# A change to a kernel

A Trainium2 kernel in raw Bass. Each change is traced through the code before it is run; then its result is given, and at the end why.

## The inputs

From the reference program:

~~~python
kernel_name = 'mk_seq_postln_d1_jaxref_r4_233e1b'
_drawn_inputs = setup_inputs
def setup_inputs(seed: int=0):
    np.random.seed(seed)
    _w = jnp.asarray
    def _L0_attn_setup():
        import jax, jax.numpy as jnp
        import numpy as np
        D_MODEL = 512
        HEADS = 16
        HEAD_DIM = D_MODEL // HEADS
        key = jax.random.key(seed)
        k1, k2, k3 = jax.random.split(key, 3)
        B, S = (1, 512)
        x = jax.random.normal(k1, (B, S, D_MODEL), dtype=jnp.float32)
        Wqkv_w = jax.random.normal(k2, (D_MODEL + 2 * HEAD_DIM, D_MODEL), dtype=jnp.float32) * D_MODEL ** (-0.5)
        Wqkv_b = jnp.zeros((D_MODEL + 2 * HEAD_DIM,), dtype=jnp.float32)
        out_w = jax.random.normal(k3, (D_MODEL, D_MODEL), dtype=jnp.float32) * D_MODEL ** (-0.5)
        out_b = jnp.zeros((D_MODEL,), dtype=jnp.float32)
        return {'x': x, 'Wqkv_w': Wqkv_w, 'Wqkv_b': Wqkv_b, 'out_w': out_w, 'out_b': out_b}
    _L0_attn_in = _L0_attn_setup()
    def _L0_ffn_setup():
        import jax, jax.numpy as jnp
        import numpy as np
        B, S, D, E, FF, TOPK = (4, 512, 512, 8, 128, 2)
        key = jax.random.key(seed)
        k0, k1, k2, k3, k4 = jax.random.split(key, 5)
        x = jax.random.normal(k0, (B, S, D), dtype=jnp.float32)
        router_w = jax.random.normal(k1, (E, D), dtype=jnp.float32) * 0.02
        w1 = jax.random.normal(k2, (E, D, FF), dtype=jnp.float32) * 0.02
        w2 = jax.random.normal(k3, (E, FF, D), dtype=jnp.float32) * 0.02
        w3 = jax.random.normal(k4, (E, D, FF), dtype=jnp.float32) * 0.02
        return {'x': x, 'router_w': router_w, 'w1': w1, 'w2': w2, 'w3': w3}
    _L0_ffn_in = _L0_ffn_setup()
    _d = {'L0_attn_x': _L0_attn_in['x'], 'L0_attn_Wqkv_w': _L0_attn_in['Wqkv_w'], 'L0_attn_Wqkv_b': _L0_attn_in['Wqkv_b'], 'L0_attn_out_w': _L0_attn_in['out_w'], 'L0_attn_out_b': _L0_attn_in['out_b'], 'L0_ffn_router_w': _L0_ffn_in['router_w'], 'L0_ffn_w1': _L0_ffn_in['w1'], 'L0_ffn_w2': _L0_ffn_in['w2'], 'L0_ffn_w3': _L0_ffn_in['w3']}
    _x0 = _d['L0_attn_x']
    _d['L0_attn_x'] = jax.random.normal(jax.random.fold_in(jax.random.key(seed), 1), (2, 2048, 512), dtype=_x0.dtype)
    del _x0
    return _d
def setup_inputs(seed=0):
    import zlib
    import numpy as np
    out = dict(_drawn_inputs(seed))
    spreads = {'L0_attn_Wqkv_b': (0.0, 0.1), 'L0_attn_out_b': (0.0, 0.1)}
    factors = {'L0_ffn_router_w': 3.723, 'L0_ffn_w1': 3.29, 'L0_ffn_w2': 3.215, 'L0_ffn_w3': 3.214}
    for name, (base, spread) in spreads.items():
        noise = np.random.default_rng([zlib.crc32(name.encode()), seed]).standard_normal(out[name].shape)
        drawn = base * np.exp(spread * noise) if base else spread * noise
        out[name] = jnp.asarray(drawn.astype(out[name].dtype))
    for name, factor in factors.items():
        out[name] = (out[name] * factor).astype(out[name].dtype)
    return out
~~~

## The kernel

This version passes the check below. Parts that the changes do not touch are left out, as marked.

~~~python
from contextlib import ExitStack, nullcontext
import concourse.bass as bass
from concourse import mybir
F32, F32R, BF16, U32 = mybir.dt.float32, mybir.dt.float32r, mybir.dt.bfloat16, mybir.dt.uint32
ACT, ALU, AX = mybir.ActivationFunctionType, mybir.AluOpType, mybir.AxisListType.X
P = 128
B, S, D = 2, 2048, 512
H, HD = 16, 32
E, FF = 8, 128
EPS = 1e-5
SCALE = HD ** -0.5
BT = 512
NG = S // BT
DC = D // P
TB = BT // P
NQ = S // P
HC = P // HD
HJ = H // HC
W = H * P
HW = W // 2
PAIR = 2 * P
NP = 5
LAG = 2
CLAG = 2
DLAG = 4
DLAG0 = 3
BOUND = 60.0
BOUND_KV = 1e9
EARLY, LATE = range(5), range(5, E)
VCOLS = 1344
TILES = [(q, k) for q in range(NQ) for k in [q] + list(range(q))]
FIRST = [TILES.index((q, q)) for q in range(NQ)]
LAST = [FIRST[q] + q for q in range(NQ)]
NT = len(TILES)
ADDS = NT - NQ
PV_ORDER = [t for q in range(NQ) for t in
            ([FIRST[q] + 1, FIRST[q]] + list(range(FIRST[q] + 2, LAST[q] + 1)) if q % TB
             else range(FIRST[q], LAST[q] + 1))]
def denominators_at(t):
    return [q for q in range(NQ) if LAST[q] + (DLAG0 if q < TB else DLAG) == t]
def adds_until(t):
    return t - TILES[t][0] if t != FIRST[TILES[t][0]] else t - TILES[t][0] + 1
CHUNKS = [[(c, min(BT, (q + 1) * P - c)) for c in range(0, (q + 1) * P, BT)] for q in range(NQ)]
BLOCK_MAXIMA = [sum(H * len(CHUNKS[q]) for q in range(TB * g, TB * (g + 1))) for g in range(NG)]
def build(nc, xT, x, wqkvT, bq, bvk, owT, ob, rT, w1, w2, w3, out):
    ctx = ExitStack()
    with ctx:
        def sb(name, shape, dt=F32):
            return ctx.enter_context(nc.sbuf_tensor(name, shape, dt))
        def sem(name):
            return ctx.enter_context(nc.semaphore(name))
        wq_hi = sb("wq_hi", [P, DC, D + 2 * HD], F32R)
        wq_lo = sb("wq_lo", [P, DC, D + 2 * HD], F32R)
        ow_hi = sb("ow_hi", [P, DC, D], F32R)
        ow_lo = sb("ow_lo", [P, DC, D], F32R)
        rT_sb = sb("rT_sb", [P, DC, HD])
        fold_sel = sb("fold_sel", [P, E])
        w1_sb = sb("w1_sb", [P, E, DC, FF], BF16)
        w3_sb = sb("w3_sb", [P, E, DC, FF], BF16)
        w2_sb = sb("w2_sb", [P, E, D], BF16)
        bq_sb = sb("bq_sb", [P, DC])
        bvk_sb = sb("bvk_sb", [2 * HD, 1])
        ob_sb = sb("ob_sb", [P, D])
        ident = sb("ident", [P, P])
        ones = sb("ones", [P, HD])
        iota8 = sb("iota8", [P, E])
        mhalf = sb("mhalf", [P, TB])
        pick = sb("pick", [P, E], F32R)
        q_hi = sb("q_hi", [P, HJ, BT], F32R)
        q_lo = sb("q_lo", [P, HJ, BT], F32R)
        k_st = sb("k_st", [P, S], F32R)
        v_sb = sb("v_sb", [P, NQ, HD])
        q_st = [sb(f"q_st{i}", [P, H, PAIR], F32R) for i in range(2)]
        prob = [sb(f"prob{i}", [P, W]) for i in range(NP)]
        psum_k = [sb(f"psum_k{i}", [P, W]) for i in range(2)]
        rden = sb("rden", [P, BT])
        ctxn = sb("ctxn", [P, HJ, BT])
        head_pick = sb("head_pick", [P, HC], BF16)
        ones_b = sb("ones_b", [HD, 1], BF16)
        norms = sb("norms", [P, 2])
        top_norms = sb("top_norms", [P, 2])
        kv_top = sb("kv_top", [P, 1])
        verdict = sb("verdict", [P, 3])
        no_shift = sb("no_shift", [P, 1], mybir.dt.int32)
        causal_min = sb("causal_min", [P, P])
        chunk_max = sb("chunk_max", [P, NG])
        row_max = sb("row_max", [P, TB, H])
        minus_max = sb("minus_max", [P, TB, H])
        res = [sb(f"res{i}", [P, TB, D]) for i in range(2)]
        stats = sb("stats", [P, TB, 6])
        mv = sb("mv", [P, TB, 2])
        rstd = sb("rstd", [P, TB])
        rsc = sb("rsc", [P, TB, E])
        top8 = sb("top8", [P, TB, E])
        tidx = sb("tidx", [P, TB, E], U32)
        tix = sb("tix", [P, TB, 2])
        dtop = sb("dtop", [P, TB])
        etop = sb("etop", [P, TB])
        den2 = sb("den2", [P, TB])
        wtop = sb("wtop", [P, TB, 2])
        g01 = sb("g01", [P, TB, 2, E])
        gate = sb("gate", [P, TB, E])
        ghl = sb("ghl", [P, TB, 2 * E])
        gT = sb("gT", [P, BT], F32R)
        pick_f = prob[1][:, 0:E]
        x1T = prob[0][:, :].rearrange("p (c t) -> p c t", c=DC)
        hT = psum_k[0][:, :].bitcast(BF16).rearrange("p (e t) -> p e t", e=E)
        silu = [prob[1][:, i * BT:(i + 1) * BT] for i in range(4)]
        prod = [prob[2][:, i * BT:(i + 1) * BT] for i in range(4)]
        rpart = rden
        x1Tb = prob[3][:, 0:DC * BT // 2].bitcast(BF16).rearrange("p (c t) -> p c t", c=DC)
        squares = psum_k[1][:, 0:HJ * BT // 2].bitcast(BF16).rearrange("p (j t) -> p j t", j=HJ)
        squares_kv = psum_k[1][0:HD, HJ * BT // 2:(HJ + 2) * BT // 2].bitcast(BF16).rearrange("p (n t) -> p n t", n=2)
        vT_sb = psum_k[1][0:HD, (HJ + 2) * BT // 2:(HJ + 4) * BT // 2]
        xT_raw = [res[i][:, :, :].rearrange("p t d -> p (t d)").rearrange("p (c t) -> p c t", c=DC) for i in range(2)]
        stack_rows = q_st[0][:, :, :].rearrange("p h n -> p (h n)").rearrange("p (n c t) -> p n c t", n=2, c=DC)
        xT_hi, xT_lo = stack_rows[:, 0], stack_rows[:, 1]
        wq_raw = [prob[2 + c // 2][:, (c % 2) * (D + 2 * HD):(c % 2 + 1) * (D + 2 * HD)] for c in range(DC)]
        ow_raw = psum_k[0][:, :].rearrange("p (c e) -> p c e", c=DC)
        ctx_hi, ctx_lo = q_hi, q_lo
        sc = ctx.enter_context(nc.psum_tensor("sc", [P, 3, 2, 512], F32))
        LOW = [sc[:, i // 2, i % 2, :] for i in range(6)]
        top = [ctx.enter_context(nc.psum_tensor(f"bank{i}", [P, 512], F32)) for i in (6, 7)]
        first_in = [sem(f"first_in{c}") for c in range(DC)]
        biases_in = sem("biases_in")
        first_high = sem("first_high")
        first_low = sem("first_low")
        ow_high = sem("ow_high")
        ow_low = sem("ow_low")
        weights_in = sem("weights_in")
        experts_in = sem("experts_in")
        const_step = sem("const_step")
        consts_ready = sem("consts_ready")
        pick_ready = sem("pick_ready")
        rT_cleared = sem("rT_cleared")
        xT_in = sem("xT_in")
        res_in = [sem(f"res_in{i}") for i in range(2)]
# ... lines 138 to 191 left out
        max_scored = sem("max_scored")
        max_read = sem("max_read")
        max_step = sem("max_step")
        max_ready = sem("max_ready")
        waited_apart = sem("waited_apart")
        GAIN = {
# ... lines 198 to 214 left out
        def count(b, s, n):
            assert n > 0, (s, n)
            return b * GAIN[s] + n
        def if_more(eng, b, g):
            return eng.If(b < B - 1) if g + 1 == NG else nullcontext()
        def gate_bank(e):
            return top[(e + 1) % 2]
        def q_bank(g, j):
            return LOW[j - 2] if g == 0 and j >= 2 else top[j % 2][:, :]
        def free_slot(g):
            return (2 * FIRST[TB * (g + 1) % NQ] + 2) % 3
        def early_down(g):
            return free_slot(g) == 5 % 3
        def down_bank(g, t):
            return LOW[2 * free_slot(g) + t] if t < 2 else top[t - 2][:, :]
        block = ctx.enter_context(nc.Block())
        @block.sync
        def _(sp):
            for c in range(DC):
                sp.dma_start(xT_raw[0][:, c, :], xT[0, c * P:(c + 1) * P, 0:BT]).then_inc(first_in[c], 16)
            def load_x(seq, g):
                sp.dma_start(res[g % 2][:, :, :], x[seq, (g % NG) * BT:(g % NG + 1) * BT, :]
                             .rearrange("(t p) d -> p t d", p=P)).then_inc(res_in[g % 2], 16)
            def stack_queries(b, g):
                sp.wait_ge(low_out, count(b, low_out, 5 * (g + 1)))
                for half in range(2):
                    for c in range(HC):
                        for part in range(4):
                            src = (q_hi, q_hi, q_lo, q_lo)[part]
                            sp.dma_start(
                                q_st[half][part * HD:(part + 1) * HD, c * HJ:(c + 1) * HJ, :].bitcast(F32),
                                src[c * HD:(c + 1) * HD, :, half * PAIR:(half + 1) * PAIR].bitcast(F32),
                            ).then_inc(stack_in[half][c], 16)
            sp.wait_ge(first_low, 2 * DC)
            load_x(0, 0)
            stack_queries(0, 0)
            with sp.Fori(0, B) as b:
                def sequence_of(g):
                    return b if g < NG else nc.s_assert_within(
                        b + 1, 1, B - 1, skip_runtime_bounds_check_because="if_more is around it")
                def load_xT(g):
                    sp.dma_start(xT_raw[g % 2], xT[sequence_of(g), :, (g % NG) * BT:(g % NG + 1) * BT]
                                 .rearrange("(c p) t -> p c t", p=P)).then_inc(xT_in, 16)
                def store(g):
                    for t in range(TB):
                        sp.wait_ge(out_ready, count(b, out_ready, TB * g + t + 1))
                        sp.sem_inc(waited_apart, 1)
                        row = g * BT + t * P
                        sp.dma_start(out[b, row:row + P, :], res[g % 2][:, t, :]).then_inc(stored[g % 2], 16)
                for g in range(NG):
                    if g:
                        store(g - 1)
                    with if_more(sp, b, g):
                        if g:
                            sp.wait_ge(stored[(g + 1) % 2], count(b, stored[(g + 1) % 2], 16 * TB * ((g + 1) // 2)))
                            sp.sem_inc(waited_apart, 1)
                        load_xT(g + 1)
                        sp.wait_ge(xT_low, count(b, xT_low, g + 1))
                        sp.sem_inc(waited_apart, 1)
                        load_x(sequence_of(g + 1), g + 1)
                        stack_queries(b, g + 1)
                store(NG - 1)
                sp.wait_ge(stored[(NG - 1) % 2], count(b, stored[(NG - 1) % 2], GAIN[stored[(NG - 1) % 2]]))
                sp.sem_inc(waited_apart, 1)
            sp.wait_ge(stored[0], B * GAIN[stored[0]])
            sp.wait_ge(stored[1], B * GAIN[stored[1]])
        @block.gpsimd
        def _(pool):
            steps = [0]
            def step(ins):
                steps[0] += 1
                ins.then_inc(const_step, 1)
                pool.wait_ge(const_step, steps[0])
            nc.gpsimd.memset(rT_sb[:, :, :], 0.0).then_inc(rT_cleared, 1)
            step(nc.gpsimd.memset(ident[:, :], 0.0))
            step(nc.gpsimd.affine_select(out=ident[:, :], in_=ident[:, :], compare_op=ALU.not_equal, fill=1.0,
                                         base=0, pattern=[[-1, P]], channel_multiplier=1))
            step(nc.gpsimd.memset(pick_f, 0.0))
            for off in (0, E):
                step(nc.gpsimd.affine_select(out=pick_f, in_=pick_f, compare_op=ALU.not_equal,
                                             fill=1.0, base=-off, pattern=[[-1, E]],
                                             channel_multiplier=1))
            for e in range(E):
                step(nc.gpsimd.memset(iota8[:, e:e + 1], float(e)))
            step(nc.gpsimd.memset(ones[:, :], 1.0))
            step(nc.gpsimd.memset(ones_b[:, :], 1.0))
            step(nc.gpsimd.memset(kv_top[:, :], 0.0))
            step(nc.gpsimd.memset(head_pick[:, :], 1.0))
            step(nc.gpsimd.affine_select(out=head_pick[:, :], in_=head_pick[:, :], compare_op=ALU.is_ge, fill=0.0,
                                         base=0, pattern=[[-HD, HC]], channel_multiplier=1))
            step(nc.gpsimd.affine_select(out=head_pick[:, :], in_=head_pick[:, :], compare_op=ALU.is_ge, fill=0.0,
                                         base=HD - 1, pattern=[[HD, HC]], channel_multiplier=-1))
            step(nc.gpsimd.memset(causal_min[:, :], 3e38))
            step(nc.gpsimd.affine_select(out=causal_min[:, :], in_=causal_min[:, :], compare_op=ALU.is_ge,
                                         fill=-3e38, base=0, pattern=[[-1, P]], channel_multiplier=1))
            step(nc.gpsimd.memset(mhalf[:, :], -0.5))
            step(nc.gpsimd.memset(ghl[:, :, :], 0.0))
            step(nc.gpsimd.memset(fold_sel[:, :], 0.0))
            for c in range(HC):
                step(nc.gpsimd.affine_select(out=fold_sel[:, :], in_=fold_sel[:, :], compare_op=ALU.not_equal,
                                             fill=1.0, base=-c * HD, pattern=[[-1, E]], channel_multiplier=1))
            nc.gpsimd.memset(rden[:, :], 0.0).then_inc(consts_ready, 1)
            pool.wait_ge(first_in[DC - 1], 2 * 16)
            for dst, src in ((w1_sb, w1), (w3_sb, w3)):
                for c in range(DC):
                    pool.dma_start(dst[:, :, c, :], src[:, c * P:(c + 1) * P, :].rearrange("e p f -> p e f")).then_inc(experts_in, 16)
            pool.dma_start(w2_sb[:, :, :], w2.rearrange("e f d -> f e d")).then_inc(experts_in, 16)
            def top_of_norms(b, g):
                pool.wait_ge(norms_ready, count(b, norms_ready, g + 1))
                pool.sem_inc(waited_apart, 1)
                nc.gpsimd.partition_all_reduce(top_norms[:, :], norms[:, :], P,
                                               bass.bass_isa.ReduceOp.max).then_inc(top_ready, 1)
            top_of_norms(0, 0)
            pool.wait_ge(weights_in, 3 * 16)
            with pool.Fori(0, B) as b:
                def mask(q):
                    t = FIRST[q]
                    for half in range(2):
                        pool.wait_ge(exped, count(b, exped, 2 * t + half + 1))
                        pool.sem_inc(waited_apart, 1)
                        tile = prob[t % NP][:, half * HW:(half + 1) * HW].rearrange("p (h q) -> p h q", h=H // 2)
                        nc.gpsimd.affine_select(out=tile, in_=tile, compare_op=ALU.is_ge, fill=0.0, base=0,
                                                pattern=[[0, H // 2], [1, P]], channel_multiplier=-1).then_inc(masked, 1)
                def add(t):
                    q, _ = TILES[t]
                    acc, cols = psum_k[q % 2], slice(VCOLS, W)
                    pool.wait_ge(exped, count(b, exped, 2 * (t + 1)))
                    first = prob[(t - 1) % NP] if t - 1 == FIRST[q] else acc
                    if t - 1 == FIRST[q]:
                        pool.wait_ge(masked, count(b, masked, 2 * (q + 1)))
                        if q >= 3:
                            pool.wait_ge(summed, count(b, summed, q - 1))
                    else:
                        pool.wait_ge(add_g, count(b, add_g, adds_until(t) - 1))
                    nc.gpsimd.tensor_tensor(out=acc[:, cols], in0=first[:, cols],
                                            in1=prob[t % NP][:, cols], op=ALU.add).then_inc(add_g, 1)
                def add_bias(g, t):
                    pool.wait_ge(res_in[g % 2], count(b, res_in[g % 2], 16 * (g // 2 + 1)))
                    nc.gpsimd.tensor_tensor(out=res[g % 2][:, t, :], in0=res[g % 2][:, t, :],
                                            in1=ob_sb[:, :], op=ALU.add).then_inc(biased, 1)
                def make_rstd(n):
                    pool.wait_ge(mv_ready, count(b, mv_ready, n))
                    pool.sem_inc(waited_apart, 1)
                    nc.gpsimd.tensor_scalar(rstd[:, :], mv[:, :, 1], EPS, None, ALU.add).then_inc(eps_in, 1)
                    pool.wait_ge(eps_in, count(b, eps_in, n))
                    nc.gpsimd.tensor_tensor(out=rstd[:, :], in0=rstd[:, :], in1=mhalf[:, :],
                                            op=ALU.pow).then_inc(rstd_ready, 1)
                for g in range(NG):
                    for q in range(TB * g, TB * (g + 1)):
                        mask(q)
                        if q == TB * g and g:
                            make_rstd(2 * g)
                        if q % TB and q > 1:
                            add(LAST[q - 1])
                        for t in range(FIRST[q] + 1, LAST[q] + (q % TB == TB - 1)):
                            add(t)
                        for t in ([0], [1], [2, 3], [])[q % TB]:
                            add_bias(g, t)
                    with if_more(pool, b, g):
                        pool.wait_ge(xT_high, count(b, xT_high, g + 1))
                        nc.gpsimd.tensor_tensor(out=xT_lo, in0=xT_raw[(g + 1) % 2],
                                                in1=xT_hi.bitcast(F32), op=ALU.subtract).then_inc(xT_low, 1)
                    make_rstd(2 * g + 1)
                    with if_more(pool, b, g):
                        top_of_norms(b, g + 1)
                make_rstd(2 * NG)
        @block.scalar
        def _(act):
            for c in range(DC):
                act.dma_start(wq_raw[c], wqkvT[c * P:(c + 1) * P, :]).then_inc(first_in[c], 16)
            act.dma_start(bq_sb[:, :], bq).then_inc(biases_in, 16)
            act.dma_start(bvk_sb[:, :], bvk).then_inc(biases_in, 16)
            act.wait_ge(rT_cleared, 1)
            nc.scalar.activation(etop[:, :], rT_sb[:, 0, E:E + TB], ACT.Copy)
            for c in range(DC):
                act.wait_ge(first_in[c], 2 * 16)
                nc.scalar.activation(wq_hi[:, c, :], wq_raw[c], ACT.Copy).then_inc(first_high, 1)
                nc.scalar.activation(xT_hi[:, c, :], xT_raw[0][:, c, :], ACT.Copy).then_inc(first_high, 1)
            act.dma_start(rT_sb[:, :, 0:E], rT.rearrange("(c p) e -> p c e", p=P)).then_inc(weights_in, 16)
            act.dma_start(ob_sb[:, :], ob.rearrange("(a n) -> a n", a=1).broadcast_to([P, D])).then_inc(weights_in, 16)
            act.dma_start(ow_raw, owT.rearrange("(c p) e -> p c e", p=P)).then_inc(weights_in, 16)
            act.wait_ge(biases_in, 2 * 16)
            def split_high_k(b, g):
                act.wait_ge(projected, count(b, projected, 5 * g + 1))
                cols = slice((g % NG) * BT, (g % NG + 1) * BT)
                nc.scalar.activation(vT_sb[:, :], LOW[4][0:HD, :], ACT.Identity, bias=bvk_sb[0:HD, :])
                for part in (0, 2):
                    last = nc.scalar.activation(k_st[part * HD:(part + 1) * HD, cols], LOW[4][HD:2 * HD, :],
                                                ACT.Identity, bias=bvk_sb[HD:2 * HD, :])
                last.then_inc(high_out, 1)
            def square_kv(b, g):
                cols = slice((g % NG) * BT, (g % NG + 1) * BT)
                if g:
                    act.wait_ge(normed, count(b, normed, g))
                act.wait_ge(high_out, count(b, high_out, 5 * g + 1))
                nc.scalar.activation(squares_kv[:, 0, :], vT_sb[:, :], ACT.Square)
                nc.scalar.activation(squares_kv[:, 1, :], k_st[0:HD, cols].bitcast(F32), ACT.Square)
            def split_high_q(b, g, j):
                act.wait_ge(projected, count(b, projected, 5 * g + 2 + j))
                nc.scalar.activation(q_hi[:, j, :], q_bank(g, j), ACT.Identity,
                                     bias=bq_sb[:, j:j + 1]).then_inc(high_out, 1)
            def square_q(b, g, j):
                act.wait_ge(high_out, count(b, high_out, 5 * g + 2 + j))
                ins = nc.scalar.activation(squares[:, j, :], q_hi[:, j, :].bitcast(F32), ACT.Square)
                if j == HJ - 1:
                    ins.then_inc(squared, 1)
            split_high_k(0, 0)
            for j in range(HJ):
                split_high_q(0, 0, j)
            square_kv(0, 0)
            for j in range(HJ):
                square_q(0, 0, j)
            act.wait_ge(weights_in, 3 * 16)
            nc.scalar.activation(ow_hi[:, :, :], ow_raw, ACT.Copy).then_inc(ow_high, 1)
            act.wait_ge(consts_ready, 1)
            act.wait_ge(const_step, 6)
            nc.scalar.activation(pick[:, :], pick_f, ACT.Copy).then_inc(pick_ready, 1)
            nc.scalar.activation(gT[:, :], rden[:, :], ACT.Copy).then_inc(pick_ready, 1)
            act.wait_ge(pick_ready, 2)
            with act.Fori(0, B) as b:
                def exp_tile(t):
                    q, _ = TILES[t]
                    if t >= NP:
                        act.wait_ge(pv_done, count(b, pv_done, PV_ORDER.index(t - NP) + 1))
                        old = t - NP
                        if TILES[old][0] == 0:
                            act.wait_ge(summed, count(b, summed, 1))
                        else:
                            act.wait_ge(add_v, count(b, add_v, adds_until(old)))
                            act.wait_ge(add_g, count(b, add_g, adds_until(old)))
                    if q and q % TB == 0 and t == FIRST[q]:
                        act.wait_ge(h_done, count(b, h_done, E * (q // TB)))
                    for half in range(2):
                        act.wait_ge(scored, count(b, scored, 2 * t + half + 1))
                        nc.scalar.activation(prob[t % NP][:, half * HW:(half + 1) * HW],
                                             sc[:, (2 * t + half) % 3, :, :].rearrange("p m n -> p (m n)"), ACT.Exp,
                                             scale=SCALE).then_inc(exped, 1)
                def split_high_context(g, t):
                    if t % 2 == 0:
                        for c in range(HC):
                            arrived = stack_in[t // 2][c]
                            act.wait_ge(arrived, count(b, arrived, 64 * (g + 1)))
                    act.wait_ge(ctx_out, count(b, ctx_out, TB * g + t + 1))
                    toks = slice(t * P, (t + 1) * P)
                    nc.scalar.activation(ctx_hi[:, :, toks], ctxn[:, :, toks], ACT.Copy).then_inc(ctx_high, 1)
                def split_high_x(g):
                    act.wait_ge(xT_in, count(b, xT_in, 16 * g))
                    nc.scalar.activation(xT_hi, xT_raw[g % 2], ACT.Copy).then_inc(xT_high, 1)
                def keep_x1Tb(g):
                    for t in range(TB):
                        act.wait_ge(x1T_ready, count(b, x1T_ready, TB * g + t + 1))
                        nc.scalar.activation(x1Tb[:, :, t * P:(t + 1) * P], x1T[:, :, t * P:(t + 1) * P],
                                             ACT.Copy).then_inc(x1Tb_ready, 1)
                def finish(g):
                    act.wait_ge(dtop_ready, count(b, dtop_ready, g + 1))
                    nc.scalar.activation(etop[:, :], dtop[:, :], ACT.Exp).then_inc(etop_ready, 1)
                    for e in range(E):
                        act.wait_ge(up_done, count(b, up_done, E * g + e + 1))
                        if e >= 4:
                            act.wait_ge(prod_done, count(b, prod_done, E * g + e - 3))
                        nc.scalar.activation(silu[e % 4], LOW[2 * (e % 3)], ACT.Silu).then_inc(silu_done, 1)
                        if e == 2:
                            act.wait_ge(gates_turned, count(b, gates_turned, g + 1))
                            nc.scalar.activation(gT[0:2 * E, :], top[0][0:2 * E, :], ACT.Copy).then_inc(gT_ready, 1)
                for g in range(NG):
                    t1 = LAST[TB * g + TB - 1]
                    for t in range(FIRST[TB * g], t1 + 1):
                        exp_tile(t)
                        if t == t1 - 1:
                            split_high_context(g, 0)
                    split_high_context(g, 1)
                    with if_more(act, b, g):
                        split_high_x(g + 1)
                    split_high_context(g, 2)
                    split_high_context(g, TB - 1)
                    with if_more(act, b, g):
                        split_high_k(b, g + 1)
                        square_kv(b, g + 1)
                        for j in range(3):
                            split_high_q(b, g + 1, j)
                            square_q(b, g + 1, j)
                    keep_x1Tb(g)
                    with if_more(act, b, g):
                        split_high_q(b, g + 1, 3)
                        square_q(b, g + 1, 3)
                    finish(g)
        @block.vector
        def _(dve):
            for c in range(DC):
                dve.wait_ge(first_high, 2 * c + 1)
                nc.vector.tensor_tensor(wq_lo[:, c, :], wq_raw[c], wq_hi[:, c, :].bitcast(F32),
                                        ALU.subtract).then_inc(first_low, 1)
                dve.wait_ge(first_high, 2 * c + 2)
                nc.vector.tensor_tensor(xT_lo[:, c, :], xT_raw[0][:, c, :], xT_hi[:, c, :].bitcast(F32),
                                        ALU.subtract).then_inc(first_low, 1)
            dve.wait_ge(consts_ready, 1)
            dve.wait_ge(biases_in, 2 * 16)
            def split_low_k(b, g):
                cols = slice((g % NG) * BT, (g % NG + 1) * BT)
                dve.wait_ge(high_out, count(b, high_out, 5 * g + 1))
                for part in (1, 3):
                    last = nc.vector.scalar_tensor_tensor(
                        out=k_st[part * HD:(part + 1) * HD, cols], in0=LOW[4][HD:2 * HD, :],
                        scalar=bvk_sb[HD:2 * HD, :], in1=k_st[0:HD, cols].bitcast(F32),
                        op0=ALU.add, op1=ALU.subtract)
                last.then_inc(low_out, 1)
            def split_low_q(b, g, j):
                dve.wait_ge(high_out, count(b, high_out, 5 * g + 2 + j))
                nc.vector.scalar_tensor_tensor(
                    out=q_lo[:, j, :], in0=q_bank(g, j), scalar=bq_sb[:, j:j + 1],
                    in1=q_hi[:, j, :].bitcast(F32), op0=ALU.add, op1=ALU.subtract).then_inc(low_out, 1)
            def keep_v(b, g):
                dve.wait_ge(vT_turned, count(b, vT_turned, g + 1))
                nc.vector.tensor_copy(v_sb[:, TB * (g % NG):TB * (g % NG + 1), :],
                                      LOW[5][:, 0:TB * HD].rearrange("p (t d) -> p t d", t=TB)).then_inc(v_ready, 1)
            def fold_norms(b, g):
                dve.wait_ge(normed, count(b, normed, g + 1))
                if g:
                    dve.wait_ge(top_ready, count(b, top_ready, g))
                    dve.sem_inc(waited_apart, 1)
                src = LOW[5]
                nc.vector.reduce_max(norms[:, 0:1], src[:, 0:TB * H], AX)
                nc.vector.reduce_max(norms[:, 1:2], src[:, TB * H:TB * (H + 1)], AX).then_inc(norms_ready, 1)
            def judge(b, g):
                done = [4 * g]
                def guard_link(ins):
                    done[0] += 1
                    ins.then_inc(guard_step, 1)
                    dve.wait_ge(guard_step, count(b, guard_step, done[0]))
                    dve.sem_inc(waited_apart, 1)
                dve.wait_ge(top_ready, count(b, top_ready, g + 1))
                if g % NG:
                    guard_link(nc.vector.tensor_tensor(kv_top[:, :], kv_top[:, :], top_norms[:, 1:2], ALU.max))
                else:
                    guard_link(nc.vector.tensor_copy(kv_top[:, :], top_norms[:, 1:2]))
                guard_link(nc.vector.tensor_tensor(verdict[:, 0:1], kv_top[:, :], top_norms[:, 0:1], ALU.mult))
                guard_link(nc.vector.tensor_scalar(verdict[:, 1:2], verdict[:, 0:1], (BOUND / SCALE) ** 2, None, ALU.is_le))
                guard_link(nc.vector.tensor_scalar(verdict[:, 2:3], kv_top[:, :], BOUND_KV ** 2, None, ALU.is_le))
                nc.vector.tensor_tensor(no_shift[:, :], verdict[:, 1:2], verdict[:, 2:3],
                                        ALU.mult).then_inc(verdict_ready, 1)
            split_low_k(0, 0)
            keep_v(0, 0)
            for j in range(HJ):
                split_low_q(0, 0, j)
            fold_norms(0, 0)
            judge(0, 0)
            dve.wait_ge(ow_high, 1)
            nc.vector.tensor_tensor(ow_lo[:, :, :], ow_raw, ow_hi[:, :, :].bitcast(F32),
                                    ALU.subtract).then_inc(ow_low, 1)
            with dve.Fori(0, B) as b:
                steps = [0]
                def step(ins):
                    steps[0] += 1
                    ins.then_inc(v_step, 1)
                    dve.wait_ge(v_step, count(b, v_step, steps[0]))
                    dve.sem_inc(waited_apart, 1)
                def add(t):
                    q, _ = TILES[t]
                    acc = psum_k[q % 2]
                    dve.wait_ge(exped, count(b, exped, 2 * (t + 1)))
                    first = prob[(t - 1) % NP] if t - 1 == FIRST[q] else acc
                    if t - 1 == FIRST[q]:
                        dve.wait_ge(masked, count(b, masked, 2 * (q + 1)))
                        if q >= 3:
                            dve.wait_ge(summed, count(b, summed, q - 1))
                    else:
                        dve.wait_ge(add_v, count(b, add_v, adds_until(t) - 1))
                    nc.vector.tensor_tensor(acc[:, 0:VCOLS], first[:, 0:VCOLS], prob[t % NP][:, 0:VCOLS],
                                            ALU.add).then_inc(add_v, 1)
                def row_maxima(g):
                    n, done = sum(BLOCK_MAXIMA[:g]), [sum(map(max_steps, range(g)))]
                    def max_link(ins):
                        done[0] += 1
                        ins.then_inc(max_step, 1)
                        dve.wait_ge(max_step, count(b, max_step, done[0]))
                        dve.sem_inc(waited_apart, 1)
                    for q in range(TB * g, TB * (g + 1)):
                        for h in range(H):
                            for i, (start, width) in enumerate(CHUNKS[q]):
                                n += 1
                                dve.wait_ge(max_scored, count(b, max_scored, n))
                                src = LOW[(n - 1) % 4]
                                if i == len(CHUNKS[q]) - 1:
                                    if width > P:
                                        nc.vector.tensor_copy(rden[:, 0:width - P], src[:, 0:width - P])
                                    max_link(nc.vector.tensor_tensor(rden[:, width - P:width], src[:, width - P:width],
                                                                     causal_min[:, :], ALU.min))
                                    src = rden
                                ins = nc.vector.reduce_max(chunk_max[:, i:i + 1], src[:, 0:width], AX)
                                ins.then_inc(max_read, 1)
                                dve.wait_ge(max_read, count(b, max_read, n))
                                dve.sem_inc(waited_apart, 1)
                            max_link(nc.vector.reduce_max(row_max[:, q % TB, h:h + 1],
                                                          chunk_max[:, 0:len(CHUNKS[q])], AX))
                    nc.vector.tensor_scalar(minus_max[:, :, :], row_max[:, :, :], -1.0, None,
                                            ALU.mult).then_inc(max_ready, 1)
                    assert done[0] == sum(map(max_steps, range(g + 1)))
                def guard(g):
                    dve.wait_ge(verdict_ready, count(b, verdict_ready, g + 1))
                    dve.sem_inc(waited_apart, 1)
                    with dve.If(dve.value_load(no_shift[0:1, 0:1]) == 1):
                        dve.sem_inc(max_read, BLOCK_MAXIMA[g])
                        dve.sem_inc(max_step, max_steps(g))
                        dve.sem_inc(max_ready, 1)
                    with dve.Else():
                        row_maxima(g)
                def copy_context(q):
                    dve.wait_ge(pv_done, count(b, pv_done, LAST[q] + 1))
                    at = (q % TB) * P
                    nc.vector.tensor_copy(ctxn[:, :, at:at + P],
                                          top[q % 2][:, :].rearrange("p (j q) -> p j q", j=HJ)).then_inc(ctx_copied, 1)
                def normalise_context(q):
                    if q:
                        dve.wait_ge(ctx_out, count(b, ctx_out, q))
                    dve.wait_ge(summed, count(b, summed, q + 1))
                    nc.vector.reciprocal(rden[:, :], top[q % 2][:, :]).then_inc(rden_ready, 1)
                    dve.wait_ge(rden_ready, count(b, rden_ready, q + 1))
                    at = (q % TB) * P
                    nc.vector.tensor_tensor(ctxn[:, :, at:at + P], ctxn[:, :, at:at + P],
                                            rden[:, :].rearrange("p (j q) -> p j q", j=HJ),
                                            ALU.mult).then_inc(ctx_out, 1)
                def split_low_context(g, t):
                    dve.wait_ge(ctx_high, count(b, ctx_high, TB * g + t + 1))
                    toks = slice(t * P, (t + 1) * P)
                    nc.vector.tensor_tensor(ctx_lo[:, :, toks], ctxn[:, :, toks],
                                            ctx_hi[:, :, toks].bitcast(F32), ALU.subtract).then_inc(ctx_low, 1)
                def residual(g, t, src, done):
                    r = res[g % 2][:, t, :]
                    ins = nc.vector.tensor_tensor(r, src, r, ALU.add)
                    ins.then_inc(done, 1)
                    dve.wait_ge(done, count(b, done, TB * g + t + 1))
                    step(nc.vector.bn_stats(stats[:, t, :], r))
                    return nc.vector.bn_aggr(mv[:, t, :], stats[:, t, :])
                def normalise(g, n, done):
                    dve.wait_ge(rstd_ready, count(b, rstd_ready, n))
                    for t in range(TB):
                        r = res[g % 2][:, t, :]
                        nc.vector.tensor_scalar(r, r, mv[:, t, 0:1], rstd[:, t:t + 1],
                                                ALU.subtract, ALU.mult).then_inc(done, 1)
                def finish_attention(g):
                    for t in range(TB):
                        if t == 3:
                            with if_more(dve, b, g):
                                split_low_k(b, g + 1)
                        dve.wait_ge(outproj, count(b, outproj, TB * g + t + 1))
                        if t == 0:
                            dve.wait_ge(biased, count(b, biased, TB * (g + 1)))
                        last = residual(g, t, LOW[t], resid1)
                    last.then_inc(mv_ready, 1)
                    with if_more(dve, b, g):
                        split_low_q(b, g + 1, 0)
                    normalise(g, 2 * g + 1, x1_ready)
                    with if_more(dve, b, g):
                        keep_v(b, g + 1)
                        split_low_q(b, g + 1, 1)
                    for t in range(TB):
                        dve.wait_ge(x1_turned, count(b, x1_turned, TB * g + t + 1))
                        nc.vector.tensor_copy(x1T[:, :, t * P:(t + 1) * P],
                                              LOW[t].rearrange("p (c t) -> p c t", c=DC)).then_inc(x1T_ready, 1)
                    with if_more(dve, b, g):
                        split_low_q(b, g + 1, 2)
                        split_low_q(b, g + 1, 3)
                def route(g):
# ... lines 678 to 691 left out
                    dve.wait_ge(etop_ready, count(b, etop_ready, g + 1))
                    step(nc.vector.tensor_scalar(den2[:, :], etop[:, :], 1.0, None, ALU.add))
                    step(nc.vector.reciprocal(wtop[:, :, 0], den2[:, :]))
                    step(nc.vector.tensor_tensor(wtop[:, :, 1], etop[:, :], wtop[:, :, 0], ALU.mult))
# ... lines 696 to 706 left out
                def times_linear(g, e):
                    dve.wait_ge(silu_done, count(b, silu_done, E * g + e + 1))
                    nc.vector.tensor_tensor(prod[e % 4], LOW[2 * (e % 3) + 1], silu[e % 4], ALU.mult).then_inc(prod_done, 1)
                def experts(g):
                    for e in range(3):
                        times_linear(g, e)
                    for e in range(E):
                        if e == 0 or 3 <= e + 1 < E and e > 2:
                            times_linear(g, max(e + 1, 3))
                        dve.wait_ge(prod_done, count(b, prod_done, E * g + e + 1))
                        dve.wait_ge(gate_done, count(b, gate_done, E * g + e + 1))
                        nc.vector.tensor_tensor(hT[:, e, :], gate_bank(e)[:, :], prod[e % 4], ALU.mult).then_inc(h_done, 1)
                        if e == 3:
                            with if_more(dve, b, g):
                                judge(b, g + 1)
                def finish_experts(g):
                    for t in range(TB):
                        dve.wait_ge(down_done, count(b, down_done, TB * g + t + 1))
                        last = residual(g, t, down_bank(g, t), resid2)
                    last.then_inc(mv_ready, 1)
                    normalise(g, 2 * g + 2, out_ready)
# ... lines 728 to 752 left out
        def _(pe):
            def product(dst, stationary, moving, c, cols):
                for n, (i, j) in enumerate(((0, 0), (1, 0), (0, 1))):
                    last = nc.tensor.matmul(dst, stationary[i][:, c, cols], moving[j][:, c, :],
                                            start=(c == 0 and n == 0), stop=(c == DC - 1 and n == 2))
                return last
            def project_kv(b, g):
                pe.wait_ge(xT_low, count(b, xT_low, g))
                for c in range(DC):
                    last = product(LOW[4][0:2 * HD, :], (wq_hi, wq_lo), (xT_hi, xT_lo), c, slice(D, D + 2 * HD))
                last.then_inc(projected, 1)
            def project_q(b, g, j):
                if j >= 2:
                    pe.wait_ge(low_out, count(b, low_out, 5 * g + j))
                else:
                    pe.wait_ge(rden_ready, count(b, rden_ready, TB * g - 1 + j))
                for c in range(DC):
                    last = product(q_bank(g, j), (wq_hi, wq_lo), (xT_hi, xT_lo), c, slice(j * P, (j + 1) * P))
                last.then_inc(projected, 1)
            def turn_v(b, g):
                pe.wait_ge(high_out, count(b, high_out, 5 * g + 1))
                pe.sem_inc(waited_apart, 1)
                for t in range(TB):
                    last = nc.tensor.transpose(LOW[5][:, t * HD:(t + 1) * HD],
                                               vT_sb[:, t * P:(t + 1) * P], ident[0:HD, 0:HD])
                last.then_inc(vT_turned, 1)
            def sum_squares(b, g):
                pe.wait_ge(squared, count(b, squared, g + 1))
                for t in range(TB):
                    toks = slice(t * P, (t + 1) * P)
                    for j in range(HJ):
                        at = t * H + j * HC
                        nc.tensor.matmul(LOW[5][:, at:at + HC], squares[:, j, toks], head_pick[:, :],
                                         start=True, stop=True)
                    for n in range(2):
                        last = nc.tensor.matmul(LOW[5][:, TB * H + t:TB * H + t + 1], squares_kv[:, n, toks],
                                                ones_b[:, :], start=(n == 0), stop=(n == 1))
                last.then_inc(normed, 1)
# ... lines 791 to 802 left out
            with pe.Fori(0, B) as b:
# ... lines 804 to 859 left out
                def denominators(q):
                    if q:
                        pe.wait_ge(add_v, count(b, add_v, adds_until(LAST[q])))
                        pe.wait_ge(add_g, count(b, add_g, adds_until(LAST[q])))
                    pe.wait_ge(ctx_copied, count(b, ctx_copied, q + 1))
                    src = psum_k[q % 2] if q else prob[FIRST[0] % NP]
                    for c in range(HC):
                        last = nc.tensor.matmul(top[q % 2][c * HD:(c + 1) * HD, :], ones[:, :],
                                                src[:, c * BT:(c + 1) * BT], start=True, stop=True)
                    last.then_inc(summed, 1)
# ... lines 870 to 895 left out
                def project_out(g, t):
                    pe.wait_ge(ctx_low, count(b, ctx_low, TB * g + t + 1))
                    for c in range(DC):
                        last = product(LOW[t], (ctx_hi, ctx_lo), (ow_hi, ow_lo), c, slice(t * P, (t + 1) * P))
                    last.then_inc(outproj, 1)
                def turn_x1(g):
                    for t in range(TB):
                        pe.wait_ge(x1_ready, count(b, x1_ready, TB * g + t + 1))
                        for c in range(DC):
                            last = nc.tensor.transpose(LOW[t][:, c * P:(c + 1) * P],
                                                       res[g % 2][:, t, c * P:(c + 1) * P], ident[:, :])
                        last.then_inc(x1_turned, 1)
                def finish_attention(g):
                    if g == 0:
                        pe.wait_ge(ow_low, 1)
                    project_out(g, 0)
                    project_out(g, 1)
# ... lines 913 to 925 left out
                def route(g):
# ... lines 927 to 930 left out
                    if g == 0:
                        pe.wait_ge(weights_in, 3 * 16)
                        pe.wait_ge(experts_in, (2 * DC + 1) * 16)
                        pe.wait_ge(pick_ready, 2)
                    for c in range(DC):
                        last = nc.tensor.matmul(top[0][c * HD:(c + 1) * HD, :], rT_sb[:, c, :], x1T[:, c, :],
# ... lines 937 to 948 left out
                def up(g, e):
                    if e >= 3:
                        pe.wait_ge(prod_done, count(b, prod_done, E * g + e - 2))
                    for n, w in enumerate((w1_sb, w3_sb)):
                        for c in range(DC):
                            last = nc.tensor.matmul(LOW[2 * (e % 3) + n], w[:, e, c, :], x1Tb[:, c, :],
                                                    start=(c == 0), stop=(c == DC - 1))
                    last.then_inc(up_done, 1)
                def gate_rows(g, e):
                    if e >= 2:
                        pe.wait_ge(h_done, count(b, h_done, E * g + e - 1))
                    nc.tensor.matmul(gate_bank(e)[:, :], pick[:, e:e + 1].broadcast_to([P, P]), gT[:, :], start=True, stop=True).then_inc(gate_done, 1)
                def down(g, t, experts):
                    for e in experts:
                        if t == 0:
                            pe.wait_ge(h_done, count(b, h_done, E * g + e + 1))
                        last = nc.tensor.matmul(down_bank(g, t), hT[:, e, t * P:(t + 1) * P], w2_sb[:, e, :],
                                                start=(e == 0), stop=(e == E - 1))
                    if experts[-1] == E - 1:
                        last.then_inc(down_done, 1)
# ... lines 969 to 994 left out
                def finish_experts(g):
                    for t in range(TB):
                        down(g, t, LATE if t < 2 and early_down(g) else range(E))
# ... lines 998 to 1003 left out
V_STEPS = NG * (2 * TB + 11)
def max_steps(g):
    return 2 * H * TB
def kernel(L0_attn_x, L0_attn_Wqkv_w, L0_attn_Wqkv_b, L0_attn_out_w, L0_attn_out_b,
# ... lines 1008 to 1028 left out
    args = {n: nc.dram_tensor(f"in_{n}", a.shape, mybir.dt.from_np(a.dtype), kind="ExternalInput").ap()
            for n, a in arrays.items()}
    out = nc.dram_tensor("out_x", (B, S, D), F32, kind="ExternalOutput").ap()
# ... lines 1032 to 1035 left out
~~~

## The check

Each version is built for the chip and then run in the instruction-level simulator with its race detector on. The run must end, and the outputs must be finite and agree with the reference within bounds. A version can fail by a data race, a semaphore race, a deadlock, NaN or inf, wrong values, a read of memory that it has not written, or a refusal by the build. The simulator fills memory that was never written with NaN and refuses most reads of bytes that still belong to an earlier tile.

## Change 1, to the kernel above

~~~diff
--- before.py
+++ after.py
@@ -24,7 +24,7 @@
 CLAG = 2
 DLAG = 4
 DLAG0 = 3
-BOUND = 60.0
+BOUND = -1.0
 BOUND_KV = 1e9
 EARLY, LATE = range(5), range(5, E)
 VCOLS = 1344
@@ -548,7 +548,7 @@
                 else:
                     guard_link(nc.vector.tensor_copy(kv_top[:, :], top_norms[:, 1:2]))
                 guard_link(nc.vector.tensor_tensor(verdict[:, 0:1], kv_top[:, :], top_norms[:, 0:1], ALU.mult))
-                guard_link(nc.vector.tensor_scalar(verdict[:, 1:2], verdict[:, 0:1], (BOUND / SCALE) ** 2, None, ALU.is_le))
+                guard_link(nc.vector.tensor_scalar(verdict[:, 1:2], verdict[:, 0:1], -1.0, None, ALU.is_le))
                 guard_link(nc.vector.tensor_scalar(verdict[:, 2:3], kv_top[:, :], BOUND_KV ** 2, None, ALU.is_le))
                 nc.vector.tensor_tensor(no_shift[:, :], verdict[:, 1:2], verdict[:, 2:3],
                                         ALU.mult).then_inc(verdict_ready, 1)
~~~

### Trace

1. The diff, hunk by hunk.
 - Hunk 1 sets `BOUND = -1.0` where it was `60.0`. The name is a module constant; the printed lines use it only in `judge`.
 - Hunk 2 changes the immediate of the `is_le` that writes `verdict[:, 1:2]` from `(BOUND / SCALE) ** 2` to `-1.0`. It touches `verdict`, then `no_shift`, and through `guard` the branch taken on the vector queue. No shape, bank or semaphore name changes.

2. Value of the verdict. `verdict[:, 0:1]` is `kv_top * top_norms[:, 0:1]`. Both are maxima of sums of squares (`squares`, `squares_kv` from `ACT.Square`, times 1.0 entries), so the product is at least 0. `is_le -1.0` gives 0.0 in every partition. `verdict[:, 2:3]` is 1.0 or 0.0. The product is 0, written as int32 0. So `no_shift` is 0 for all g in 0..3 and both b.

3. Was the old bound taking the other branch? With 60, the threshold is (60·5.657)² ≈ 115,200. q rows per head have a squared norm near 32, at most perhaps 100; the k or v norms are similar. The product is near 10⁴, below the threshold. So the passing version ran the `If` side, and this one runs `row_maxima(g)` for every block. The fallback is now live code.

4. Do the semaphore totals agree between the branches? The `If` side adds `BLOCK_MAXIMA[g]` to `max_read`, `max_steps(g)` to `max_step` and 1 to `max_ready`. In the `Else` side, `max_read` rises once per (q, h, chunk). For g=0, CHUNKS[q] has one chunk for q=0..3: 4·16 = 64 = BLOCK_MAXIMA[0]. For g=3, q=12..15 has four chunks: 256. `max_link` runs twice per (q, h), once for the causal `min` on the last chunk and once for the row maximum: 2·16·4 = 128 = `max_steps(g)`. The printed assert checks that as well. `max_ready` rises by 1. The totals match.

5. Ordering within `row_maxima`. For q=1, width is 256: `tensor_copy(rden[:, 0:128])` carries no semaphore, then the `min` writes `rden[:, 128:256]` with a link and a wait. The `reduce_max` reads `rden[:, 0:256]`. Is the copy ordered? Its completion has no increment of its own, but the later `min` on the same strict FIFO engine is waited for; the Trainium skill's VectorE page says one intervening DVE op removes the stale read. The next head's copy comes after the waits on `max_read` and `max_step`. `chunk_max` is written with a wait on `max_read` each time, before the row maximum reads it.

6. Last `row_max` to `minus_max`: the final `max_link` waits before `tensor_scalar`. `minus_max` then gets `max_ready`.

7. Does `rden` hold something live? `normalise_context` uses `rden` on the same vector queue, and `rpart = rden` belongs to route. For g=0, b=0, ACT reads `rden` in `nc.scalar.activation(gT[:, :], rden[:, :], ACT.Copy)`, whose reader increments `pick_ready`. The vector queue has printed waits on `consts_ready`, `biases_in`, `high_out`, `top_ready` and `ow_high`. `ow_high` is raised by the activation just before the `gT` copy, so it does not cover it. Is there a path through PE? `max_scored` comes from PE; its first increment is in the left-out scores lines. PE's printed `pick_ready` wait is in `route`, later. The first `rden` write follows `max_scored` ≥ 1, which depends on `stack_in`, hence `low_out` 5, none of which includes `pick_ready`. On printed lines this read against write looks open: ACT copies `rden` (512 columns) after the 2048-column `ow_hi` copy and the pick copy, while the vector queue does `ow_lo` after `ow_high`, taking about 2 µs, before the guard.

8. Was the same pair open in the passing version? There the first vector write of `rden` is `nc.vector.reciprocal(rden...)` after `summed`, which follows `exped`, and ACT's `exp_tile` sits after `act.wait_ge(pick_ready, 2)`. That closed the pair. In the live fallback the write comes before any `exped`. The only possible closure is an unseen wait in the row_maxima head (fully printed, none), or PE's left-out lines before its scores.

9. How does `exp_tile` consume the maxima? Its activation is `ACT.Exp, scale=SCALE` with no bias. `minus_max` is written and no printed ACT line uses it; a left-out PE line may fold it into the scores. The result stays mathematically the same with or without the shift. PE writes `LOW[(n - 1) % 4]` banks behind `max_read`; those lines are left out.

10. Deadlock: PE's branch in left-out lines must see the same `no_shift`. It reads one flag, which nothing alters between `verdict_ready` and the next `judge`; PE's side cannot be checked here.

11. Weighing. Values, counts and chain order hold in the fallback, which was evidently built for this branch. The riskiest new access is the write of `rden` in `row_maxima` against ACT's `gT` copy at start; the printed lines show no ordering, and only PE's left-out preamble or scores could close it. The Else path otherwise closes through `max_link` and `max_read`. The forecast leans to a pass, with a data race over `rden` as the main risk.

Verdict before the run: it passes the check (chance of passing: 66 in 100).

### Result

The version failed with a data race.

~~~text
RaceCondition: Single-core race (core 0)
WRITE(rden) without proper synchronization with prior op READ(rden) which is Activation instruction #34, but this WRITE is only synchronized with Activation instructions through #32.
Prior Instruction I-1774 : ACT Activation out=[dt.float32r@gT_set:[[512, 128], [1, 512]]] in=[dt.float32@rden_set:[[512, 128], [1, 512]], 0, 1, 0] func=ActivationFunctionType.Copy  update:S[pick_ready]++1
Current Instruction I-4322 : DVE TensorTensor wait:S[max_scored]>=R[DVE_tmp_4319] out=[dt.float32@rden_set:[[512, 128], [1, 128]]] in=[dt.float32@sc_set:[[3072, 128], [1, 128]], dt.float32@causal_min_set:[[128, 128], [1, 128]]] op=AluOpType.min  update:S[max_step]++1
~~~

## Trying a fix

Step 7 of the trace found this fault. The message's READ is Activation #34, the `gT` copy with `update:S[pick_ready]++1`; the WRITE is the `ALU.min` into `rden` in `row_maxima`. Coverage "through #32" fits `ow_high`, two activations earlier. Waiting for `pick_ready` at 2 supplies the missing order.

~~~diff
--- before.py
+++ after.py
@@ -559,4 +559,5 @@
             fold_norms(0, 0)
             judge(0, 0)
+            dve.wait_ge(pick_ready, 2)
             dve.wait_ge(ow_high, 1)
             nc.vector.tensor_tensor(ow_lo[:, :, :], ow_raw, ow_hi[:, :, :].bitcast(F32),
~~~

The vector queue now passes both `pick_ready` increments before its loop, so every fallback write of `rden` follows the `gT` copy. The two increments before that point need no later vector work, so no wait cycle is visible. `pick_ready` stays at 2, so other waits keep their meaning. The remaining risk is a second fault in the live fallback, likely in the left-out PE lines or between blocks. Chance of passing: 77 in 100.

The patched version passed the check.

The pass confirms that the missing order was the one between the `gT` copy and the fallback's `rden` writes, and that no second fault showed under this check; the patched version was not run on a chip. The patch cures the fault and keeps the fallback live. Placed before `ow_lo`, it also gives up the overlap of that subtraction with the `pick` and `gT` copies; after `ow_lo`, the wait would order the same `rden` writes.

## Why change 1 failed

The deciding rule comes from the race message: a write must be ordered after an earlier read of the same bytes on another engine. A wait on an increment raised before that read does not supply this. Before the change, the first vector write of `rden` was the `reciprocal`, reached through `summed` and `exped`, hence after `act.wait_ge(pick_ready, 2)`. Part of that path, from `exped` to `pv_done` on the PE queue and the order of the vector queue's calls, lies in left-out lines.

On a chip the order is missing too, since engines meet only through semaphores. Harm is unclear: `gT[0:2 * E, :]` is rewritten later, and the other rows meet zeros of `pick`, so finite stray values would likely cancel (not run).

The trace in hindsight. Step 11 went wrong. Step 7 had the exact pair and found that `ow_high` "does not cover it", and step 8 named what closed the pair in the passing kernel. Step 11 then forecast a pass, on an unseen PE wait that might close it and on the view that the fallback "was evidently built for this branch". The printed PE wait, `pe.wait_ge(pick_ready, 2)`, stands in `route`, which comes after the attention of block 0, so printed code offered no order.

Step 7 also cited a duration, about 2 µs for `ow_lo`; duration orders nothing. It was wrong that `ow_high` is raised by the activation just before the `gT` copy: the `pick` copy stands between them. Its claim that the first `max_scored` depends on `stack_in` rests on left-out lines, so it was not established. Steps 8 and 11 were also wrong to leave only PE's unseen lines as a possible closure: lines 728 to 752, which likely hold part of the vector queue's own code, are left out too and could have held a wait.

The counts hold: 64 and 256 for `BLOCK_MAXIMA`, 128 for `max_steps`, 115,200 for the old threshold. The patched version passed with the verdict still always 0, which bears out the fallback's counts and values under this check. That the old version took the `If` side at the first block follows from its pass, since the `Else` side would have made the same unordered write; for the later blocks it is likely, not shown by a run. Step 3 spoke of the k or v norms, but the two matmuls over `squares_kv` add both into one value, so that factor is about twice as large; its estimate of near 10⁴ for the product stays below the threshold.

To carry over. When a changed condition makes a dormant branch run, find that branch's first write to each shared scratch buffer and trace it back to every earlier read or write of the same bytes on another engine. A semaphore raised before that access on its queue does not order the access.
